# A change to a kernel

A Trainium2 kernel in raw Bass. Each change is traced through the code before it is run; then its result is given, and at the end why.

## The inputs

From the reference program:

~~~python
kernel_name = 'mk_macaron_d1_jaxref_r4_07f131'
~~~

The reference program's inputs, by name, type and shape:

~~~text
L0_attn_x: float32 [4, 1024, 256]
L0_attn_ln1_w: float32 [256]
L0_attn_ln2_w: float32 [256]
L0_attn_wq: float32 [256, 256]
L0_attn_wk: float32 [256, 256]
L0_attn_wv: float32 [256, 256]
L0_attn_wo: float32 [256, 256]
L0_attn_wi: float32 [256, 16]
L0_attn_bi: float32 [16]
L0_attn_wf: float32 [256, 16]
L0_attn_bf: float32 [16]
L0_attn_w_gate: float32 [256, 704]
L0_attn_w_up: float32 [256, 704]
L0_attn_w_down: float32 [704, 256]
L0_ffn_gate_W: float32 [8, 256]
L0_ffn_gate_b: float32 [8]
L0_ffn_wi_W: float32 [1024, 256]
L0_ffn_wi_b: float32 [1024]
L0_ffn_wo_W: float32 [256, 1024]
L0_ffn_wo_b: float32 [256]
L0_ffn_lora_A: float32 [8, 4, 256]
L0_ffn_lora_B: float32 [8, 1024, 4]
~~~

## The kernel

This version passes the check below. Parts that the changes do not touch are left out, as marked.

~~~python
import numpy as np
import concourse.bass as bass
import concourse.mybir as mybir
from concourse.alu_op_type import AluOpType as ALU
P = 128
N_SEQ, SEQ, D = 4, 1024, 256
TILES = 4
BLOCK = TILES * P
BLOCKS = N_SEQ * SEQ // BLOCK
DC = D // P
F = 1024
FT = F // P
E, R = 8, 4
ER = E * R
GW = E + ER
H, HD = 16, 16
HV = HD + 1
HH = P // HD
I = 704
IT = -(-I // P)
KI = D + 2 * H
QUAD = 4
NQ = H // QUAD
# ... lines 24 to 30 left out
class Signal:
    def __init__(self, sem, per, step=1):
        self.sem, self.per, self.step = sem, per, step
    def at(self, run, count):
        value = (run * self.per + count) * self.step
# ... lines 36 to 71 stand in the diff
    with ctx:
        def sb(name, shape, dt=F32):
            return ctx.enter_context(nc.sbuf_tensor(name, shape, dt))
        def sig(name, per=1, step=1):
            return Signal(ctx.enter_context(nc.semaphore(name)), per, step)
        ident = sb("ident", [P, P])
        ident4 = sb("ident4", [P, QUAD * P])
        headmask = sb("headmask", [P, DC * HH * HV])
        headsel = sb("headsel", [H, DC, P])
        prio = sb("prio", [P, TILES, E])
        zeros = sb("zeros", [H, P])
# ... lines 83 to 85 left out
        wi_h, wi_l = pair("wi", [P, DC, F])
        wo_h, wo_l = pair("wo", [P, FT, D])
        wq_h, wq_l = pair("wq", [P, DC, D])
        wkv_h, wkv_l = pair("wkv", [P, DC, KI + D])
        wao_h, wao_l = pair("wao", [P, DC, D])
        wgu_h, wgu_l = pair("wgu", [P, DC, 2 * I])
        wd_h, wd_l = pair("wd", [P, IT, D])
# ... lines 93 to 95 left out
        half_wo_b = sb("half_wo_b", [P, D])
        gate_bias = sb("gate_bias", [P, 2 * H])
        ln1 = sb("ln1", [P, DC])
        ln2 = sb("ln2", [P, DC])
# ... lines 100 to 107 left out
        xT = sb("xT", [P, DC, BLOCK])
        xT_h, xT_l = pair("xT", [P, DC, BLOCK])
# ... lines 110 to 118 left out
        fT = narrow[0:H].rearrange("h (j t) -> h j t", j=TILES)
        fTz = narrow[32:32 + H].rearrange("h (j t) -> h j t", j=TILES)
        u_hi = narrow[2 * ER:LS]
        r_h = sb("r_h", [P, 2, BLOCK], F32R)
        r_l = sb("r_l", [P, 2, BLOCK], F32R)
# ... lines 124 to 129 left out
        hT_h, hT_l = pair("hT", [P, DC, BLOCK])
# ... lines 131 to 140 left out
        decay = sb("decay", [P, TILES * H + DC * TILES])
# ... lines 142 to 152 left out
        yT_h, yT_l = pair("yT", [P, DC, P])
        th, gm = pt[:, 0], pt[:, 1]
        m_h = sb("m_h", [P, 2, BLOCK], F32R)
        m_l = sb("m_l", [P, 2, BLOCK], F32R)
        wo_b = y[:, 0]
        psum = [ctx.enter_context(nc.psum_tensor(f"bank{n}", [P, 512], F32)) for n in range(8)]
        T, U, A = psum[0:2], psum[2:4], psum[4:8]
        parts_d = nc.dram_tensor("parts_scratch", (2, 3, H, HD, BLOCK), BF16).ap()
        f_d = nc.dram_tensor("f_scratch", (TILES, NQ, QUAD * P), F32).ap()
        s_const = sig("const_loaded", 1, 16)
# ... lines 163 to 172 left out
        f_tr, f_x32, f_xh, f_xl = sig("f_tr", DC), sig("f_x32", DC), sig("f_xh", DC), sig("f_xl", DC)
        f_route, f_sel, f_u = sig("f_route"), sig("f_sel", 6), sig("f_u", 3)
        f_uT, f_uh, f_ul = sig("f_uT"), sig("f_uh", 2), sig("f_ul")
        f_up, f_rh, f_rl, f_dn, f_y = sig("f_up", FT), sig("f_rh", FT), sig("f_rl", FT), sig("f_dn", FT), sig("f_y", TILES)
        a_stats, a_mean, a_small = sig("a_stats", 2 * TILES), sig("a_mean", 11), sig("a_small", 7)
        a_pow = sig("a_pow", 3)
        a_z, a_h, a_xc, a_xx = sig("a_z", TILES), sig("a_h", 2 * TILES), sig("a_xc"), sig("a_xx")
        a_tr, a_hh, a_hl = sig("a_tr", 2 * DC), sig("a_hh", 2 * DC), sig("a_hl", 2 * DC)
        a_q, a_q32 = sig("a_q", DC), sig("a_q32", DC)
        a_pa, a_r1, a_pb, a_pc = sig("a_pa", 2 * DC), sig("a_r1", 2 * DC), sig("a_pb", 2 * DC), sig("a_pc", 2 * DC)
        a_kv, a_k32, a_g, a_clip = sig("a_kv", 2 * TILES), sig("a_k32", TILES), sig("a_g", TILES), sig("a_clip", TILES)
        a_i, a_tf, a_v, a_f = sig("a_i", TILES), sig("a_tf", TILES), sig("a_v", TILES), sig("a_f", TILES)
        a_kT, a_fT, a_fTs, a_cum = sig("a_kT", DC), sig("a_fT"), sig("a_fTs", 2), sig("a_cum", TILES)
        a_dT, a_dec = sig("a_dT"), sig("a_dec")
        d_parts = sig("d_parts", 2 * 3 * DC, 16)
# ... lines 188 to 190 left out
        a_D, a_S, a_P, a_wv, a_O = (sig(n, TILES * NQ) for n in ("a_D", "a_S", "a_P", "a_wv", "a_O"))
        a_oi, a_t1, a_o, a_den, a_y = sig("a_oi", TILES), sig("a_t1", TILES), sig("a_o", TILES), sig("a_den", 3 * TILES), sig("a_y", TILES)
        a_state, a_cm, a_cb = sig("a_state", TILES), sig("a_cm", TILES), sig("a_cb", 2 * TILES + 2)
        a_yT, a_yh, a_yl, a_wo, a_x2 = (sig(n, TILES) for n in ("a_yT", "a_yh", "a_yl", "a_wo", "a_x2"))
        a_gu, a_th, a_m1, a_m, a_mh, a_ml, a_md = sig("a_gu", 2 * IT), sig("a_th", IT), sig("a_m1", IT), sig("a_m", IT), sig("a_mh", IT), sig("a_ml", IT), sig("a_md", IT)
# ... lines 196 to 198 left out
        early = [(z, a["wi"][0:P], wi_h[:, 0], wi_l[:, 0]), (xc, a["wi"][P:D], wi_h[:, 1], wi_l[:, 1]),
                 (x_mid, a["lora"], lora_b[0:LS2], None),
                 (hn, woT[:, 0:half_ft], wo_h[:, 0:half_ft], wo_l[:, 0:half_ft]),
                 (q32, woT[:, half_ft:FT], wo_h[:, half_ft:FT], wo_l[:, half_ft:FT])]
        n_early_lo = len(early) + 1
        wgu_in = [(a["wgu"][c * P:(c + 1) * P].unsqueeze(1), wgu_h[:, c:c + 1], wgu_l[:, c:c + 1], ln2[:, c:c + 1], 1.0)
                  for c in range(DC)]
        rows_of = lambda name: a[name].rearrange("(c p) n -> p c n", p=P)
        last_rows = I - (IT - 1) * P
        late = [(rows_of("wq"), wq_h, wq_l, ln1, 1.0), (rows_of("wkv"), wkv_h, wkv_l, ln1, 1.0),
                (rows_of("wao"), wao_h, wao_l, None, 1.0), *wgu_in,
                (a["wd"][0:(IT - 1) * P].rearrange("(c p) n -> p c n", p=P), wd_h[:, 0:IT - 1], wd_l[:, 0:IT - 1], None, 0.5),
                (a["wd"][(IT - 1) * P:I].unsqueeze(1), wd_h[0:last_rows, IT - 1:IT], wd_l[0:last_rows, IT - 1:IT], None, 0.5)]
        def late_stage(n):
            hi = late[n][1]
            rows, c, cols = hi.shape
            return arena[0:rows, n % 2, 0:c * cols].rearrange("p (c n) -> p c n", c=c)
        consts = [(ident[:], a["ident"]), (ident4[:], a["ident4"]), (headmask[:], a["headmask"]),
# ... lines 217 to 221 left out
                  (ln1[:], a["ln1"]), (ln2[:], a["ln2"])]
        def flat(ap):
            return ap.rearrange("p a b -> p (a b)") if len(ap.shape) == 3 else ap
        def held(engine, value):
            return value if isinstance(value, int) else engine.snap(value)
        def ffn1_run(b):
# ... lines 228 to 241 stand in the diff
            play(1, None, 0, 1, 2)
            with engine.Fori(2, BLOCKS) as t:
                play(t, t * 2 - 2, t - 1, t * 2 - 1, t * 2)
            play(BLOCKS, 2 * BLOCKS - 2, BLOCKS - 1, None, 2 * BLOCKS - 1)
            play(BLOCKS + 1, 2 * BLOCKS - 1, None, None, None)
        block = ctx.enter_context(nc.Block())
        @block.sync
        def _(sp):
            def load_x(b):
                sp.dma_start(x_in[:], a["x"][bass.ds(b, 1)].rearrange("a j p d -> p (a j) d")).then_inc(s_xin.sem, 16)
            sp.dma_start(x_in[:], a["x"][0].rearrange("j p d -> p j d")).then_inc(s_xin.sem, 16)
            for n, (stage, src, hi, lo) in enumerate(early):
                dst = stage[0:hi.shape[0]]
                if len(src.shape) == 2:
                    dst = flat(dst)
                sp.dma_start(dst, src).then_inc(s_early[n].sem, 16)
                if n == 0:
                    for to, of in consts:
                        sp.dma_start(to, of).then_inc(s_const.sem, 16)
            for n, (src, hi, lo, _, _) in enumerate(late):
                sp.wait_ge(s_late_lo.sem, s_late_lo.at(0, n - 1))
                sp.dma_start(late_stage(n), src).then_inc(s_late[n % 2].sem, 16)
            def load(run, b, first, k):
                if isinstance(b, int) and b == 0:
                    return
                value = held(sp, f_y.at(ffn1_run(b - 1), TILES))
                sp.wait_ge(s_const.sem, s_const.at(len(consts), 0))
                sp.wait_ge(f_y.sem, value)
                load_x(b)
            def fin(run, b, first, k):
                if not first:
                    value = held(sp, f_y.at(run, TILES))
                    sp.wait_ge(s_const.sem, s_const.at(len(consts), 0))
                    sp.wait_ge(f_y.sem, value)
                    sp.dma_start(out[bass.ds(b, 1)].rearrange("a j p d -> p (a j) d"), x_out[:]).then_inc(s_xout.sem, 16)
            def store_parts(b, u):
                for n, (sem, part) in enumerate(((a_pa, pa), (a_pb, pb), (a_pc, pc))):
                    sp.wait_ge(sem.sem, sem.at(b, DC * (u + 1)))
                    for m in range(DC):
                        sp.dma_start(parts_d[u, n, m * HH:(m + 1) * HH].rearrange("h e t -> (h e) t"), part[:, m]
                                     ).then_inc(d_parts.sem, 16)
            def q(b, m):
                if m == DC - 1:
# ... lines 285 to 291 stand in the diff
                    sp.wait_ge(a_S.sem, a_S.at(b - 1, TILES * NQ))
                for u, (dst, order) in enumerate(((qs, (0, 0, 1, 1, 0, 2)), (ks, (0, 1, 0, 1, 2, 0)))):
                    for slot, n in enumerate(order):
                        src = parts_d[u, n, :, :, half * (BLOCK // 2):(half + 1) * (BLOCK // 2)]
                        sp.dma_start(dst[slot * HD:(slot + 1) * HD], src.rearrange("h e t -> e h t")).then_inc(d_stack.sem, 16)
            def load_f(b, u):
                j, g = divmod(u, NQ)
                value = held(sp, d_f.at(b, NQ))
                sp.wait_ge(s_const.sem, s_const.at(len(consts), 0))
                sp.wait_ge(d_f.sem, value)
                sp.wait_ge(a_P.sem, a_P.at(b, u - NQ + 1))
                sp.wait_ge(a_wv.sem, a_wv.at(b, u - NQ + 1))
                sp.dma_start(dm[:, g], f_d[j, g].partition_broadcast(P)).then_inc(d_fb[g].sem, 16)
            def fT_(b, k):
                store_parts(b, 1)
                sp.wait_ge(a_fTs.sem, a_fTs.at(b, 1))
                for g in range(NQ):
                    sp.wait_ge(d_fb[g].sem, d_fb[g].at(b - 1, TILES))
                for g in range(NQ):
                    sp.dma_start(f_d[:, g].rearrange("j (h t) -> h j t", h=QUAD), fTz[QUAD * g:QUAD * (g + 1)]).then_inc(d_f.sem, 16)
                for u in range(NQ):
                    load_f(b, u)
            def mix(b, u):
                if u + NQ < TILES * NQ:
                    load_f(b, u + NQ)
            schedule(sp, {"f_load": load, "f_fin": fin, "a_q": q, "a_fT": fT_, "a_stack": load_stack, "a_mix": mix})
            sp.wait_ge(s_xout.sem, s_xout.at(BLOCKS, 0))
        @block.gpsimd
        def _(pool):
            nc.gpsimd.memset(minus_half[:], -0.5).then_inc(s_setup.sem, 1)
            def split_late():
                pool.wait_ge(s_const.sem, s_const.at(len(consts), 0))
                pool.wait_ge(s_early_lo.sem, s_early_lo.at(n_early_lo, 0))
                scaled = 0
                for n, (src, hi, lo, factors, const) in enumerate(late):
                    s = late_stage(n)
                    pool.wait_ge(s_late[n % 2].sem, s_late[n % 2].at(n // 2 + 1, 0))
                    if factors is not None:
# ... lines 330 to 333 left out
                    elif const != 1.0:
# ... lines 335 to 340 left out
            def ln(run, b, first, k):
                if isinstance(run, int) and run == 0:
                    pool.wait_ge(s_setup.sem, s_setup.at(n_setup, 0))
                pool.wait_ge(f_var.sem, f_var.at(run, 1))
                nc.gpsimd.tensor_tensor(f_rs[:], f_ve[:], minus_half[:], ALU.pow).then_inc(f_rstd.sem, 1)
                pool.wait_ge(f_xn.sem, f_xn.at(run, TILES))
# ... lines 347 to 352 stand in the diff
                nc.gpsimd.tensor_tensor(a_sm[:, 1], a_sm[:, 0], minus_half[:], ALU.pow).then_inc(a_pow.sem, 1)
                pool.wait_ge(a_small.sem, a_small.at(b, 6))
                nc.gpsimd.tensor_tensor(a_sm[:, 2], a_sm[:, 0], minus_half[:], ALU.pow).then_inc(a_pow.sem, 1)
                nc.gpsimd.tensor_copy(xc[:], x_mid[:]).then_inc(a_xc.sem, 1)
            def split(b, u):
                for m in range(DC):
                    n = DC * u + m
                    pool.wait_ge(a_pb.sem, a_pb.at(b, n + 1))
                    nc.gpsimd.tensor_tensor(pc[:, m], r1[:, m], pb[:, m], ALU.subtract).then_inc(a_pc.sem, 1)
            def mix(b, u):
                j, g = divmod(u, NQ)
                pool.wait_ge(a_D.sem, a_D.at(b, u + 1))
                if j:
                    pool.wait_ge(a_state.sem, a_state.at(b, j))
                else:
                    pool.wait_ge(a_state.sem, a_state.at(b - 1, TILES))
                w = dm[:, g].rearrange("p (h t) -> p h t", h=QUAD)[:, :, P - 1:P].to_broadcast([P, QUAD, HV])
                heads = slice(QUAD * g, QUAD * (g + 1))
                pool.wait_ge(a_v.sem, a_v.at(b, j + 1))
                nc.gpsimd.tensor_tensor(wv[:, heads], vp[:, j, heads], w, ALU.mult).then_inc(a_wv.sem, 1)
            def aln2(b, k):
# ... lines 374 to 376 left out
                nc.gpsimd.tensor_tensor(xc[:], xc[:], z[:], ALU.add).then_inc(a_xx.sem, 1)
            def gu(b, i):
                rows = P if i < IT - 1 else last_rows
                pool.wait_ge(a_mh.sem, a_mh.at(b, i + 1))
                if i > 1:
# ... lines 382 to 388 stand in the diff
            act.wait_ge(s_const.sem, s_const.at(len(consts), 0))
            nc.scalar.mul(half_wo_b[:], wo_b, 0.5).then_inc(s_setup.sem, 1)
            for n, (stage, src, hi, lo) in enumerate(early):
                act.wait_ge(s_early[n].sem, s_early[n].at(1, 0))
                nc.scalar.copy(flat(hi), flat(stage[0:hi.shape[0]])).then_inc(s_early_hi.sem, 1)
                if lo is None:
                    act.wait_ge(s_early_lo.sem, s_early_lo.at(n + 1, 0))
                    nc.scalar.copy(hi[LS:LS + 1], flat(stage[LS:LS + 1])).then_inc(s_early_hi.sem, 1)
# ... lines 397 to 404 stand in the diff
                act.wait_ge(f_uT.sem, f_uT.at(run, 1))
                nc.scalar.copy(u_st[0:2 * ER], T[1][0:2 * ER]).then_inc(f_uh.sem, 1)
                act.wait_ge(f_ul.sem, f_ul.at(run - 1, 1))
                nc.scalar.copy(u_hi.bitcast(F32R), T[1][2 * ER:LS]).then_inc(f_uh.sem, 1)
            def relu(run, b, first, f):
                act.wait_ge(f_up.sem, f_up.at(run, f + 1))
                act.wait_ge(f_dn.sem, f_dn.at(run, f - 1))
                nc.scalar.activation(r_h[:, f % 2], U[f % 2][:], ACT.Relu).then_inc(f_rh.sem, 1)
            def atr(b, k):
                for c in range(DC):
                    act.wait_ge(a_tr.sem, a_tr.at(b, c + 1))
                    act.wait_ge(a_gu.sem, a_gu.at(b - 1, 2 * IT))
                    nc.scalar.copy(hT_h[:, c], A[c][:]).then_inc(a_hh.sem, 1)
            def atr2(b, k):
                for c in range(DC):
                    act.wait_ge(a_tr.sem, a_tr.at(b, DC + c + 1))
                    act.wait_ge(a_kv.sem, a_kv.at(b, 2 * TILES))
                    nc.scalar.copy(hT_h[:, c], A[c][:]).then_inc(a_hh.sem, 1)
            def q(b, m):
                act.wait_ge(a_q.sem, a_q.at(b, m + 1))
                act.wait_ge(a_oi.sem, a_oi.at(b - 1, TILES))
                nc.scalar.copy(q32[:, m], A[2 + m][:]).then_inc(a_q32.sem, 1)
                act.wait_ge(d_parts.sem, d_parts.at(b - 1, 6 * DC))
                nc.scalar.copy(pa[:, m], A[2 + m][:]).then_inc(a_pa.sem, 1)
                second_part(b, m)
            def second_part(b, n):
                act.wait_ge(a_r1.sem, a_r1.at(b, n + 1))
                nc.scalar.copy(pb[:, n % DC], r1[:, n % DC]).then_inc(a_pb.sem, 1)
            def kv(b, j):
# ... lines 434 to 441 left out
            def kT(b, k):
# ... lines 443 to 458 left out
            def yT_(b, j):
# ... lines 460 to 465 left out
            def gu(b, i):
                rows = P if i < IT - 1 else last_rows
# ... lines 468 to 476 left out
        def _(dve):
# ... lines 478 to 507 left out
            def ln(run, b, first, k):
# ... lines 509 to 524 left out
            def tr(run, b, first, k):
                for c in range(DC):
                    dve.wait_ge(f_xh.sem, f_xh.at(run, c + 1))
                    v.tensor_tensor(xT_l[:, c], T[c][:], xT_h[:, c].bitcast(F32), ALU.subtract).then_inc(f_xl.sem, 1)
            def gate(run, b, first, k):
# ... lines 530 to 550 left out
            def lora(run, b, first, k):
# ... lines 552 to 558 left out
            def fin(run, b, first, k):
# ... lines 560 to 567 left out
            def aln(b, k):
# ... lines 569 to 589 left out
                for j in range(TILES):
                    dve.wait_ge(a_z.sem, a_z.at(b, j + 1))
                    v.tensor_scalar(hn[:, j], z[:, j], a_sm[:, 2, j:j + 1], None, ALU.mult).then_inc(a_h.sem, 1)
            def atr(b, k, n=0):
                for c in range(DC):
                    dve.wait_ge(a_hh.sem, a_hh.at(b, n + c + 1))
                    v.tensor_tensor(hT_l[:, c], A[c][:], hT_h[:, c].bitcast(F32), ALU.subtract).then_inc(a_hl.sem, 1)
            def q(b, m):
                dve.wait_ge(a_pa.sem, a_pa.at(b, m + 1))
                dve.wait_ge(a_pc.sem, a_pc.at(b, 0))
                v.tensor_tensor(r1[:, m], A[2 + m][:], pa[:, m], ALU.subtract).then_inc(a_r1.sem, 1)
            def kv(b, j):
                dve.wait_ge(a_k32.sem, a_k32.at(b, j + 1))
                dve.wait_ge(a_tf.sem, a_tf.at(b, 0))
                v.tensor_tensor(g32[:, j], A[0][:, D:D + 2 * H], gate_bias[:], ALU.add).then_inc(a_g.sem, 1)
                dve.wait_ge(a_g.sem, a_g.at(b, j + 1))
                v.tensor_scalar(g32[:, j, 0:H], g32[:, j, 0:H], -10.0, 10.0, ALU.max, ALU.min).then_inc(a_clip.sem, 1)
                dve.wait_ge(a_i.sem, a_i.at(b, j + 1))
                dve.wait_ge(a_kv.sem, a_kv.at(b, 2 * j + 2))
                v.tensor_tensor(vp[:, j, :, 0:HD], A[1][:, 0:D].rearrange("p (h d) -> p h d", h=H),
                                vp[:, j, :, HD:HV].to_broadcast([P, H, HD]), ALU.mult).then_inc(a_v.sem, 1)
                dve.wait_ge(a_tf.sem, a_tf.at(b, j + 1))
                v.tensor_scalar(fg[:, j], fg[:, j], 0.5, 0.5, ALU.mult, ALU.add).then_inc(a_f.sem, 1)
            def kT(b, k):
                for m in range(DC):
                    dve.wait_ge(a_pa.sem, a_pa.at(b, DC + m + 1))
                    dve.wait_ge(a_pc.sem, a_pc.at(b, m + 1))
                    v.tensor_tensor(r1[:, m], A[2 + m][:], pa[:, m], ALU.subtract).then_inc(a_r1.sem, 1)
            def fT_(b, k):
                dve.wait_ge(a_fTs.sem, a_fTs.at(b, 2))
# ... lines 620 to 638 stand in the diff
                dve.wait_ge(a_o.sem, a_o.at(b, j + 1))
                v.tensor_scalar(den[:, 0], o1[:, :, HD], 1.0, None, ALU.max).then_inc(a_den.sem, 1)
                dve.wait_ge(a_den.sem, a_den.at(b, 3 * j + 1))
# ... lines 642 to 645 left out
                if j > 1:
                    dve.wait_ge(a_yT.sem, a_yT.at(b, j - 1))
                else:
# ... lines 649 to 654 stand in the diff
                for m in range(DC):
                    last = TILES * H + m * TILES + j
                    v.scalar_tensor_tensor(cb[:, m], cb[:, m], decay[:, last:last + 1], cm[:, m], ALU.mult, ALU.add
                                           ).then_inc(a_cb.sem, 1)
                dve.wait_ge(a_cb.sem, a_cb.at(b, 2 * j + 2))
                if j == TILES - 1:
                    v.tensor_scalar(flat(cb[:]), flat(cb[:]), keep[:, 0:1], None, ALU.mult).then_inc(a_cb.sem, 1)
                    v.tensor_scalar(keep[:], keep[:], -1.0, 1.0, ALU.mult, ALU.add).then_inc(a_cb.sem, 1)
            def yT_(b, j):
                dve.wait_ge(a_yh.sem, a_yh.at(b, j + 1))
                v.tensor_tensor(flat(yT_l[:]), A[0][:, 0:D], flat(yT_h[:]).bitcast(F32), ALU.subtract).then_inc(a_yl.sem, 1)
            def wo(b, j):
                dve.wait_ge(a_wo.sem, a_wo.at(b, j + 1))
                v.tensor_tensor(z[:, j], A[0][:, D:2 * D], z[:, j], ALU.add).then_inc(a_x2.sem, 1)
            def aln2(b, k):
# ... lines 670 to 676 left out
                v.tensor_tensor(a_mv[:, 2], a_st[:, :, 2], a_st[:, :, 5], ALU.add).then_inc(a_mean.sem, 1)
                dve.wait_ge(a_mean.sem, a_mean.at(b, 8))
                v.tensor_tensor(a_mv[:, 3], a_mv[:, 0], a_mv[:, 1], ALU.add).then_inc(a_mean.sem, 1)
                dve.wait_ge(a_mean.sem, a_mean.at(b, 9))
                v.tensor_scalar(a_mv[:, 5], a_mv[:, 2], 1.0 / D, 1e-6, ALU.mult, ALU.add).then_inc(a_mean.sem, 1)
                dve.wait_ge(a_mean.sem, a_mean.at(b, 11))
                v.scalar_tensor_tensor(a_sm[:, 3], a_mv[:, 3], 0.5, a_mv[:, 5], ALU.mult, ALU.add).then_inc(a_small.sem, 1)
                dve.wait_ge(a_pow.sem, a_pow.at(b, 3))
                dve.wait_ge(a_tr.sem, a_tr.at(b, DC))
                dve.wait_ge(a_pc.sem, a_pc.at(b, 2 * DC))
                for j in range(TILES):
                    v.tensor_scalar(hn[:, j], z[:, j], a_sm[:, 4, j:j + 1], None, ALU.mult).then_inc(a_h.sem, 1)
            def gu(b, i):
                rows = P if i < IT - 1 else last_rows
                dve.wait_ge(a_th.sem, a_th.at(b, i + 1))
                dve.wait_ge(a_ml.sem, a_ml.at(b, i))
                v.scalar_tensor_tensor(gm[:rows], th[:rows], 1.0, A[2][:rows], ALU.add, ALU.mult).then_inc(a_m1.sem, 1)
                dve.wait_ge(a_m1.sem, a_m1.at(b, i + 1))
                dve.wait_ge(a_gu.sem, a_gu.at(b, 2 * i + 2))
                v.tensor_tensor(gm[:rows], A[3][:rows], gm[:rows], ALU.mult).then_inc(a_m.sem, 1)
            def mfin(b, k):
                dve.wait_ge(a_md.sem, a_md.at(b, IT))
                dve.wait_ge(a_xx.sem, a_xx.at(b, 1))
                dve.wait_ge(s_xout.sem, s_xout.at(b, 0))
                for j in range(TILES):
                    v.tensor_tensor(x_out[:, j], A[j // 2][:, (j % 2) * D:(j % 2 + 1) * D], xc[:, j], ALU.add
                                    ).then_inc(a_x3.sem, 1)
            dve.wait_ge(s_setup.sem, s_setup.at(n_setup, 0))
# ... lines 705 to 756 stand in the diff
                    pe.wait_ge(f_ul.sem, f_ul.at(run, 1))
# ... lines 758 to 768 stand in the diff
                else:
# ... lines 770 to 787 stand in the diff
                for n, (lo_col, hi_col) in enumerate(((0, KI), (KI, KI + D))):
                    if n:
# ... lines 790 to 811 stand in the diff
                pe.wait_ge(a_cum.sem, value)
# ... lines 813 to 822 stand in the diff
                if u < 2:
                    pe.wait_ge(a_r1.sem, a_r1.at(b, 2 * DC))
                else:
                    pe.wait_ge(a_P.sem, a_P.at(b, u - 1))
                t = slice((j % 2) * P, (j % 2 + 1) * P)
# ... lines 828 to 834 stand in the diff
                if u == 0:
                    pe.wait_ge(a_fTs.sem, a_fTs.at(b, 2))
                elif g == 0:
                    pe.wait_ge(a_x2.sem, a_x2.at(b, j))
                for n in range(QUAD):
# ... lines 840 to 846 stand in the diff
                pe.wait_ge(a_cb.sem, a_cb.at(b, 2 * j))
# ... lines 848 to 874 stand in the diff
                    pe.wait_ge(a_P.sem, a_P.at(b, TILES * NQ))
# ... lines 876 to 898 stand in the diff
    g = {name: np.asarray(v) for name, v in inputs.items()}
    att = lambda name: g["L0_attn_" + name]
    ffn = lambda name: g["L0_ffn_" + name]
    cat = np.concatenate
    lora = ffn("lora_B").transpose(0, 2, 1).reshape(ER, F)
    bias = ffn("wi_b")[None]
    head = np.arange(P) // HD
    arrays = {
        "x": att("x").reshape(BLOCKS, TILES, P, D),
        "wi": ffn("wi_W").T, "wo": ffn("wo_W").T,
        "lora": cat([lora, lora, lora, bias, bias]),
        "wq": att("wq"), "wkv": cat([att("wk"), att("wi"), att("wf"), att("wv")], axis=1), "wao": att("wo"),
        "wgu": cat([att("w_gate"), att("w_up")], axis=1), "wd": att("w_down"),
        "route_w": cat([ffn("gate_W"), ffn("lora_A").reshape(ER, D)]).T,
        "route_b": ffn("gate_b"), "wo_b": ffn("wo_b"), "gate_bias": cat([att("bi"), att("bf")]),
        "ln1": att("ln1_w").reshape(DC, P).T, "ln2": att("ln2_w").reshape(DC, P).T,
        "ident": np.eye(P, dtype=np.float32), "ident4": np.tile(np.eye(P, dtype=np.float32), (1, QUAD)),
        "headmask": np.tile(np.repeat(head[:, None] == np.arange(HH), HV, axis=1), (1, DC)).astype(np.float32),
        "headsel": np.stack([np.arange(H)[:, None] == head + m * HH for m in range(DC)], axis=1).astype(np.float32),
# ... lines 918 to 922 left out
    out = nc.dram_tensor("out", (BLOCKS, TILES, P, D), F32, kind="ExternalOutput").ap()
# ... lines 924 to 926 left out
~~~

## The check

Each version is built for the chip and then run in the instruction-level simulator with its race detector on. The run must end, and the outputs must be finite and agree with the reference within bounds. A version can fail by a data race, a semaphore race, a deadlock, NaN or inf, wrong values, a read of memory that it has not written, or a refusal by the build. The simulator fills memory that was never written with NaN and refuses most reads of bytes that still belong to an earlier tile.

## Change 1, to the kernel above

~~~diff
--- before.py
+++ after.py
@@ -36,36 +36,27 @@
         return max(value, 0) if isinstance(value, int) else value
 def iteration(ffn2, att, ffn1, ffn2_next):
     present = {"2": ffn2, "a": att, "1": ffn1, "n": ffn2_next}
-    steps = ["1 load", "2 tr", "a ln", "2 gate", "a tr", "2 up 0", "a q 0", "2 lora", "a q 1", "2 up 1", "2 act 0",
-             "a kv 0", "2 act 1", "2 down 0", "2 up 2", "a kv 1", "2 act 2", "2 down 1", "2 up 3", "a kv 2", "2 act 3",
-             "2 down 2", "2 up 4", "a kv 3", "2 act 4", "2 down 3", "a kT", "a fT", "2 up 5", "1 ln", "2 act 5",
-             "a decay", "a stack 0", "2 down 4", "2 up 6", "2 act 6", "2 down 5", "2 up 7", "2 act 7", "2 down 6",
-             "2 down 7", "2 fin", "1 tr"]
-    steps += ["1 gate", "1 up 0", "1 lora", "1 up 1"]
-    for j in range(TILES):
-        u = NQ * j
-        steps += [f"a score {u}", f"a score {u + 1}"]
-        if j:
-            steps += [f"a yT {j - 1}", f"1 act {j}", f"a wo {j - 1}", f"1 down {j}"]
-        else:
-            steps += [f"1 act {j}", f"1 down {j}"]
-        steps += [f"a mix {u}", f"a score {u + 2}", f"a mix {u + 1}", f"a score {u + 3}", f"a mix {u + 2}",
-                  f"1 up {j + 2}", f"a mix {u + 3}", f"a carry {j}"]
-        if j == 1:
-            steps += ["a stack 1"]
-    steps += [f"1 act {TILES}", f"a yT {TILES - 1}", f"1 down {TILES}", f"a wo {TILES - 1}", "1 act 5", "a ln2",
-              "1 up 6", "1 down 5", "1 act 6", "a tr2"]
-    for i in range(IT):
-        steps += [f"a gu {i}"]
-        if i == 0:
-            steps += ["1 up 7", "1 act 7"]
-        if i:
-            steps += [f"a mdown {i - 1}"]
-    steps += ["1 down 6", f"a mdown {IT - 1}", "a mfin", "n ln", "1 down 7", "1 fin"]
-    for text in steps:
-        stage, step, *k = text.split()
-        if present[stage]:
-            yield stage, step, int(k[0]) if k else 0
+    order = """
+        1 load; 2 tr; 2 up 0; 2 up 1 & 2 gate; a ln; 2 lora; 2 act 0; 2 up 2; 2 act 1; 2 down 0; 2 up 3; 2 act 2; a tr; 2 down 1;
+        2 up 4; 2 act 3; a q 0; 2 down 2; a q 1; 2 act 4; a kv 0; 2 down 3; 2 up 5; a kv 1; 2 act 5; 2 down 4; a kv 2;
+        2 up 6; a kv 3; 2 act 6; 2 down 5; a kT; a fT; 2 up 7; a decay; 2 act 7; a stack 0; 1 ln; 2 down 6; a scan 0; a scan 1;
+        2 down 7; 2 fin; 1 tr; a scan 2; a scan 3; a carry 0; 1 up 0; a score 0; a score 1; 1 up 1 & 1 gate;
+        a mix 0 & 1 lora; a score 2; 1 act 0; a mix 1 & 1 up 2; a score 3; a mix 2 & 1 act 1; a mix 3 & 1 down 0; a scan 4; a state 0;
+        a sum 0; a scan 5; a score 4; a score 5; 1 up 3; a yT 0; a carry 1; 1 act 2; 1 down 1;
+        a wo 0; a scan 6; 1 up 4;
+        a mix 4 & 1 act 3; a score 6; a scan 7; a mix 5 & 1 down 2; a score 7; a stack 1; a mix 6; a mix 7; a state 1; a sum 1;
+        a scan 8; a scan 9; a score 8; a score 9; 1 up 5; a yT 1; a carry 2; 1 act 4; 1 down 3; a wo 1;
+        a scan 10; a mix 8; a score 10; a scan 11; a mix 9 & 1 down 4; a score 11; a mix 10; a mix 11; a state 2; a sum 2;
+        a scan 12; a scan 13; a score 12; a score 13; 1 up 6; a yT 2; a carry 3; 1 act 5; 1 down 5; a wo 2;
+        a mix 12; a scan 14; a score 14; a mix 13 & 1 up 7; a scan 15; a score 15; a mix 14 & 1 act 6; a mix 15; a state 3; a sum 3;
+        1 down 6; a yT 3; 1 act 7; a wo 3; a ln2; 1 down 7; 1 fin; a tr2;
+        a gu 0; a gu 1; a mdown 0; a gu 2; a mdown 1; a gu 3; a mdown 2; a gu 4; a mdown 3; a gu 5; a mdown 4;
+        a mdown 5; a mfin; n ln"""
+    for group in order.split(";"):
+        steps = [step.split() for step in group.split("&")]
+        steps = [(stage, name, int(k[0]) if k else 0) for stage, name, *k in steps if present[stage]]
+        if steps:
+            yield steps
 def build(nc, a, out):
     from contextlib import ExitStack
     ctx = ExitStack()
@@ -228,14 +219,15 @@
             return 0 if isinstance(b, int) and b == 0 else b * 2 - 1
         def schedule(engine, steps):
             def play(t, run2, att, run1, run_next):
-                for stage, step, k in iteration(run2 is not None, att is not None, run1 is not None, run_next is not None):
-                    f = steps.get(("a_" if stage == "a" else "f_") + step)
-                    if f and stage == "a":
-                        f(att, k)
-                    elif f:
-                        f(*{"1": (run1, t, True), "2": (run2, t - 2, False), "n": (run_next, t - 1, False)}[stage], k)
-                    if t is first and step == "ln" and "setup" in steps:
+                runs = {"1": (run1, t, True), "2": (run2, t - 2, False), "n": (run_next, t - 1, False), "a": (att,)}
+                for group in iteration(run2 is not None, att is not None, run1 is not None, run_next is not None):
+                    named = [(steps.get(("a_" if stage == "a" else "f_") + name), stage, k) for stage, name, k in group]
+                    running = [step(*runs[stage], k) for step, stage, k in named if step]
+                    while running:
+                        running = [step for step in running if step is not None and next(step, ended) is not ended]
+                    if t is first and group[0][1] == "ln" and "setup" in steps:
                         steps["setup"]()
+            ended = object()
             first = 0
             play(first, None, None, 0, None)
             first = None
@@ -285,7 +277,9 @@
                     sp.wait_ge(d_stack.sem, d_stack.at(b - 1, 2 * 2 * SLOTS))
                     store_parts(b, 0)
             def load_stack(b, half):
-                sp.wait_ge(d_parts.sem, d_parts.at(b, 2 * 3 * DC))
+                value = held(sp, d_parts.at(b, 2 * 3 * DC))
+                sp.wait_ge(s_const.sem, s_const.at(len(consts), 0))
+                sp.wait_ge(d_parts.sem, value)
                 if half:
                     sp.wait_ge(a_S.sem, a_S.at(b, TILES * NQ // 2))
                 else:
@@ -347,6 +341,13 @@
                 x = x_in if first else x_out
                 bias = half_wo_b[:].unsqueeze(1).to_broadcast([P, TILES, D])
                 nc.gpsimd.tensor_tensor(x[:], x[:], bias, ALU.add).then_inc(f_xb.sem, 1)
+            def tr(run, b, first, k):
+                pool.wait_ge(f_route.sem, f_route.at(run - 1, 1))
+                for c in range(DC):
+                    pool.wait_ge(f_xh.sem, f_xh.at(run, c + 1))
+                    pool.wait_ge(f_xl.sem, f_xl.at(run, c + 1))
+                    nc.gpsimd.tensor_tensor(xT[:, c], xT_h[:, c].bitcast(F32), xT_l[:, c].bitcast(F32), ALU.add
+                                            ).then_inc(f_x32.sem, 1)
             def aln(b, k):
                 pool.wait_ge(a_x3.sem, a_x3.at(b - 1, TILES))
                 pool.wait_ge(a_small.sem, a_small.at(b, 1))
@@ -382,7 +383,7 @@
                     pool.wait_ge(a_md.sem, a_md.at(b, i - 1))
                 nc.gpsimd.tensor_tensor(m_l[:rows, i % 2], gm[:rows], m_h[:rows, i % 2].bitcast(F32), ALU.subtract
                                         ).then_inc(a_ml.sem, 1)
-            schedule(pool, {"setup": split_late, "f_ln": ln, "a_ln": aln, "a_q": lambda b, m: split(b, 0) if m else None,
+            schedule(pool, {"setup": split_late, "f_ln": ln, "f_tr": tr, "a_ln": aln, "a_q": lambda b, m: split(b, 0) if m else None,
                             "a_kT": lambda b, k: split(b, 1), "a_mix": mix, "a_ln2": aln2, "a_gu": gu})
         @block.scalar
         def _(act):
@@ -397,8 +398,6 @@
             def tr(run, b, first, k):
                 for c in range(DC):
                     act.wait_ge(f_tr.sem, f_tr.at(run, c + 1))
-                    act.wait_ge(f_route.sem, f_route.at(run - 1, 1))
-                    nc.scalar.copy(xT[:, c], T[c][:]).then_inc(f_x32.sem, 1)
                     act.wait_ge(f_up.sem, f_up.at(run - 1, FT))
                     nc.scalar.copy(xT_h[:, c], T[c][:]).then_inc(f_xh.sem, 1)
             def lora(run, b, first, k):
@@ -620,19 +619,22 @@
                 dve.wait_ge(a_dT.sem, a_dT.at(b, 0))
                 for j in range(TILES):
                     v.tensor_tensor_scan(cumT[:, j], fT[:, j], zeros[:], 1.0, ALU.mult, ALU.add).then_inc(a_cum.sem, 1)
-            def score(b, u):
+            def scan(b, u):
                 j, g = divmod(u, NQ)
                 dve.wait_ge(d_fb[g].sem, d_fb[g].at(b, j + 1))
                 v.tensor_tensor_scan(dm[:, g], dm[:, g], ident4[:], 0.0, ALU.mult, ALU.add).then_inc(a_D.sem, 1)
+            def score(b, u):
+                g = u % NQ
                 dve.wait_ge(a_D.sem, a_D.at(b, u + 1))
                 dve.wait_ge(a_S.sem, a_S.at(b, u + 1))
                 dve.wait_ge(a_O.sem, a_O.at(b, u - 1))
                 v.tensor_tensor(pt[:, u % 2], A[2 + u % 2][:], dm[:, g], ALU.mult).then_inc(a_P.sem, 1)
+            heads = lambda bank: bank[:, 0:H * HV].rearrange("p (h d) -> p h d", h=H)
             def carry(b, j):
-                heads = lambda bank: bank[:, 0:H * HV].rearrange("p (h d) -> p h d", h=H)
                 dve.wait_ge(a_oi.sem, a_oi.at(b, j + 1))
                 cum = decay[:, j * H:(j + 1) * H].unsqueeze(2).to_broadcast([P, H, HV])
                 v.tensor_tensor(o1[:], heads(A[1]), cum, ALU.mult).then_inc(a_t1.sem, 1)
+            def sum_(b, j):
                 dve.wait_ge(a_t1.sem, a_t1.at(b, j + 1))
                 dve.wait_ge(a_O.sem, a_O.at(b, NQ * (j + 1)))
                 v.tensor_tensor(o1[:], heads(A[0]), o1[:], ALU.add).then_inc(a_o.sem, 1)
@@ -649,6 +651,7 @@
                     dve.wait_ge(a_yT.sem, a_yT.at(b, 0))
                 v.tensor_tensor(y[:, j % 2].rearrange("p (h d) -> p h d", h=H), o1[:, :, 0:HD],
                                 den[:, 2].unsqueeze(2).to_broadcast([P, H, HD]), ALU.mult).then_inc(a_y.sem, 1)
+            def state(b, j):
                 dve.wait_ge(a_state.sem, a_state.at(b, j + 1))
                 v.tensor_tensor(flat(cm[:]), A[1][:, 0:DC * HH * HV], headmask[:], ALU.mult).then_inc(a_cm.sem, 1)
                 dve.wait_ge(a_cm.sem, a_cm.at(b, j + 1))
@@ -705,52 +708,62 @@
             dve.wait_ge(s_const.sem, s_const.at(len(consts), 0))
             schedule(dve, {"setup": split_early, "f_ln": ln, "f_tr": tr, "f_gate": gate, "f_lora": lora, "f_act": relu,
                            "f_fin": fin, "a_ln": aln, "a_tr": atr, "a_q": q, "a_kv": kv, "a_kT": kT, "a_fT": fT_,
-                           "a_score": score, "a_carry": carry, "a_yT": yT_, "a_wo": wo, "a_ln2": aln2,
+                           "a_scan": scan, "a_score": score, "a_carry": carry, "a_sum": sum_, "a_state": state, "a_yT": yT_,
+                           "a_wo": wo, "a_ln2": aln2,
                            "a_tr2": lambda b, k: atr(b, k, DC), "a_gu": gu, "a_mfin": mfin})
         @block.tensor
         def _(pe):
             def product(dst, left, right, first=True, last=True, **more):
                 (lh, ll), (rh, rl) = left, right
                 nc.tensor.matmul(dst, lh, rh, start=first, stop=False, **more)
+                yield
                 nc.tensor.matmul(dst, ll, rh, start=False, stop=False, **more)
+                yield
                 return nc.tensor.matmul(dst, lh, rl, start=False, stop=last, **more)
-            def tiles(j, width=D):
-                return slice((j % 2) * width, (j % 2 + 1) * width)
+            def tiles(j):
+                return slice((j % 2) * D, (j % 2 + 1) * D)
             def tr(run, b, first, k):
                 pe.wait_ge(f_y.sem, f_y.at(run - 1, TILES))
                 for c in range(DC):
                     for j in range(TILES):
                         pe.wait_ge(f_xn.sem, f_xn.at(run, j + 1))
                         done = nc.tensor.transpose(T[c][:, j * P:(j + 1) * P], xn[:, j, c * P:(c + 1) * P], ident[:])
-                    done.then_inc(f_tr.sem, 1)
+                        if j == TILES - 1:
+                            done.then_inc(f_tr.sem, 1)
+                        yield
             def gate(run, b, first, k):
                 pe.wait_ge(f_x32.sem, f_x32.at(run, DC))
-                pe.wait_ge(f_xl.sem, f_xl.at(run, DC))
                 for j in range(TILES):
                     for c in range(DC):
                         done = nc.tensor.matmul(T[0][:, j * GW:(j + 1) * GW], xT[:, c, j * P:(j + 1) * P], route_w[:, c],
                                                 start=c == 0, stop=c == DC - 1)
-                done.then_inc(f_route.sem, 1)
+                        if j == TILES - 1 and c == DC - 1:
+                            done.then_inc(f_route.sem, 1)
+                        yield
             def up(run, b, first, f):
                 if isinstance(run, int) and run == 0 and f == 0:
                     pe.wait_ge(s_early_hi.sem, s_early_hi.at(len(early) + 1, 0))
                     pe.wait_ge(s_early_lo.sem, s_early_lo.at(n_early_lo, 0))
-                pe.wait_ge(f_xl.sem, f_xl.at(run, DC))
                 pe.wait_ge(f_rl.sem, f_rl.at(run, f - 1))
                 cols = slice(f * P, (f + 1) * P)
                 for c in range(DC):
-                    product(U[f % 2][:], (wi_h[:, c, cols], wi_l[:, c, cols]), (xT_h[:, c], xT_l[:, c]), c == 0, False)
+                    pe.wait_ge(f_xl.sem, f_xl.at(run, c + 1))
+                    yield from product(U[f % 2][:], (wi_h[:, c, cols], wi_l[:, c, cols]), (xT_h[:, c], xT_l[:, c]), c == 0, False)
+                    yield
             def lora(run, b, first, k):
                 pe.wait_ge(f_u.sem, f_u.at(run, 3))
                 pe.wait_ge(f_xl.sem, f_xl.at(run, DC))
                 for j in range(TILES):
                     done = nc.tensor.transpose(T[1][0:LS, j * P:(j + 1) * P], flat(u_rep[:, j]), ident[:])
-                done.then_inc(f_uT.sem, 1)
+                    if j == TILES - 1:
+                        done.then_inc(f_uT.sem, 1)
+                    yield
             def act_(run, b, first, f):
                 pe.wait_ge(f_ul.sem, f_ul.at(run, 1))
                 pe.wait_ge(f_uh.sem, f_uh.at(run, 1))
                 nc.tensor.matmul(U[f % 2][:], lora_b[0:LS2, f * P:(f + 1) * P], u_st[0:LS2], start=False, stop=True
                                  ).then_inc(f_up.sem, 1)
+                yield
             def down(run, b, first, f):
                 if f == 0:
                     pe.wait_ge(f_u.sem, f_u.at(run, 3))
@@ -758,11 +771,12 @@
                 pe.wait_ge(f_rl.sem, f_rl.at(run, f + 1))
                 for j in range(TILES):
                     t = slice(j * P, (j + 1) * P)
-                    done = product(T[j // 2][:, tiles(j)], (r_h[:, f % 2, t], r_l[:, f % 2, t]), (wo_h[:, f], wo_l[:, f]),
-                                   f == 0 and j % 2 == 0, f == FT - 1, skip_group_check=True)
-                done.then_inc(f_dn.sem, 1)
+                    done = yield from product(T[j // 2][:, tiles(j)], (r_h[:, f % 2, t], r_l[:, f % 2, t]), (wo_h[:, f], wo_l[:, f]),
+                                              f == 0 and j % 2 == 0, f == FT - 1, skip_group_check=True)
+                    if j == TILES - 1:
+                        done.then_inc(f_dn.sem, 1)
+                    yield
             def atr(b, k, n=0):
-                pe.wait_ge(a_h.sem, a_h.at(b, TILES * (2 if n else 1)))
                 if n:
                     pe.wait_ge(a_x2.sem, a_x2.at(b, TILES))
                     pe.wait_ge(a_cb.sem, a_cb.at(b, 2 * TILES))
@@ -770,18 +784,23 @@
                     pe.wait_ge(a_x3.sem, a_x3.at(b - 1, TILES))
                 for c in range(DC):
                     for j in range(TILES):
+                        pe.wait_ge(a_h.sem, a_h.at(b, TILES * (2 if n else 1)))
                         done = nc.tensor.transpose(A[c][:, j * P:(j + 1) * P], hn[:, j, c * P:(c + 1) * P], ident[:])
-                    done.then_inc(a_tr.sem, 1)
+                        if j == TILES - 1:
+                            done.then_inc(a_tr.sem, 1)
+                        yield
             def q(b, m):
                 if isinstance(b, int) and b == 0 and m == 0:
                     pe.wait_ge(s_late_lo.sem, s_late_lo.at(len(late), 0))
-                pe.wait_ge(a_hl.sem, a_hl.at(b, DC))
                 pe.wait_ge(a_m.sem, a_m.at(b - 1, IT))
                 cols = slice(m * P, (m + 1) * P)
                 for c in range(DC):
-                    done = product(A[2 + m][:], (wq_h[:, c, cols], wq_l[:, c, cols]), (hT_h[:, c], hT_l[:, c]),
-                                   c == 0, c == DC - 1)
-                done.then_inc(a_q.sem, 1)
+                    pe.wait_ge(a_hl.sem, a_hl.at(b, c + 1))
+                    done = yield from product(A[2 + m][:], (wq_h[:, c, cols], wq_l[:, c, cols]), (hT_h[:, c], hT_l[:, c]),
+                                              c == 0, c == DC - 1)
+                    if c == DC - 1:
+                        done.then_inc(a_q.sem, 1)
+                    yield
             def kv(b, j):
                 pe.wait_ge(a_g.sem, a_g.at(b, j))
                 t = slice(j * P, (j + 1) * P)
@@ -790,22 +809,28 @@
                         pe.wait_ge(a_v.sem, a_v.at(b, j))
                         pe.wait_ge(a_hl.sem, a_hl.at(b, DC))
                     for c in range(DC):
-                        done = product(A[n][:, 0:hi_col - lo_col], (hT_h[:, c, t], hT_l[:, c, t]),
-                                       (wkv_h[:, c, lo_col:hi_col], wkv_l[:, c, lo_col:hi_col]), c == 0, c == DC - 1)
-                    done.then_inc(a_kv.sem, 1)
+                        done = yield from product(A[n][:, 0:hi_col - lo_col], (hT_h[:, c, t], hT_l[:, c, t]),
+                                                  (wkv_h[:, c, lo_col:hi_col], wkv_l[:, c, lo_col:hi_col]), c == 0, c == DC - 1)
+                        if c == DC - 1:
+                            done.then_inc(a_kv.sem, 1)
+                        yield
             def kT(b, k):
                 pe.wait_ge(a_k32.sem, a_k32.at(b, TILES))
                 for m in range(DC):
                     pe.wait_ge(a_r1.sem, a_r1.at(b, m + 1))
                     for j in range(TILES):
                         done = nc.tensor.transpose(A[2 + m][:, j * P:(j + 1) * P], k32[:, j, m * P:(m + 1) * P], ident[:])
-                    done.then_inc(a_kT.sem, 1)
+                        if j == TILES - 1:
+                            done.then_inc(a_kT.sem, 1)
+                        yield
             def fT_(b, k):
                 pe.wait_ge(a_f.sem, a_f.at(b, TILES))
                 pe.wait_ge(a_g.sem, a_g.at(b, TILES))
                 for j in range(TILES):
                     done = nc.tensor.transpose(A[0][0:H, j * P:(j + 1) * P], fg[:, j], ident[:])
-                done.then_inc(a_fT.sem, 1)
+                    if j == TILES - 1:
+                        done.then_inc(a_fT.sem, 1)
+                    yield
             def dec(b, k):
                 value = held(pe, a_cum.at(b, TILES))
                 pe.wait_ge(s_const.sem, s_const.at(len(consts), 0))
@@ -813,10 +838,13 @@
                 pe.wait_ge(a_v.sem, a_v.at(b, TILES))
                 for j in range(TILES):
                     nc.tensor.transpose(A[1][:, j * H:(j + 1) * H], cumT[:, j], ident[0:H, 0:H])
+                    yield
                 for m in range(DC):
                     at = TILES * H + m * TILES
                     done = nc.tensor.matmul(A[1][:, at:at + TILES], headsel[:, m], cumT[:, :, P - 1], start=True, stop=True)
-                done.then_inc(a_dT.sem, 1)
+                    if m == DC - 1:
+                        done.then_inc(a_dT.sem, 1)
+                    yield
             def score(b, u):
                 j, g = divmod(u, NQ)
                 pe.wait_ge(d_stack.sem, d_stack.at(b, 2 * SLOTS * (j // 2 + 1)))
@@ -828,7 +856,9 @@
                 for n in range(QUAD):
                     h = QUAD * g + n
                     done = nc.tensor.matmul(A[2 + u % 2][:, n * P:(n + 1) * P], ks[:, h, t], qs[:, h, t], start=True, stop=True)
-                done.then_inc(a_S.sem, 1)
+                    if n == QUAD - 1:
+                        done.then_inc(a_S.sem, 1)
+                    yield
             def mix(b, u):
                 j, g = divmod(u, NQ)
                 pe.wait_ge(a_P.sem, a_P.at(b, u + 1))
@@ -840,7 +870,9 @@
                     h = QUAD * g + n
                     done = nc.tensor.matmul(A[0][:, h * HV:(h + 1) * HV], pt[:, u % 2, n * P:(n + 1) * P], vp[:, j, h],
                                             start=True, stop=True)
-                done.then_inc(a_O.sem, 1)
+                    if n == QUAD - 1:
+                        done.then_inc(a_O.sem, 1)
+                    yield
             def carry(b, j):
                 if j == 0:
                     pe.wait_ge(a_dec.sem, a_dec.at(b, 1))
@@ -848,27 +880,35 @@
                 t = slice(j * P, (j + 1) * P)
                 for m in range(DC):
                     done = nc.tensor.matmul(A[1][:, m * HH * HV:(m + 1) * HH * HV], q32[:, m, t], cb[:, m], start=True, stop=True)
-                done.then_inc(a_oi.sem, 1)
+                    if m == DC - 1:
+                        done.then_inc(a_oi.sem, 1)
+                    yield
+            def state(b, j):
                 pe.wait_ge(a_t1.sem, a_t1.at(b, j + 1))
                 pe.wait_ge(a_wv.sem, a_wv.at(b, NQ * (j + 1)))
                 for m in range(DC):
                     done = nc.tensor.matmul(A[1][:, m * HH * HV:(m + 1) * HH * HV], k32[:, j, m * P:(m + 1) * P],
                                             flat(wv[:, m * HH:(m + 1) * HH]), start=True, stop=True)
-                done.then_inc(a_state.sem, 1)
+                    if m == DC - 1:
+                        done.then_inc(a_state.sem, 1)
+                    yield
             def yT_(b, j):
                 pe.wait_ge(a_y.sem, a_y.at(b, j + 1))
                 pe.wait_ge(a_o.sem, a_o.at(b, j + 1))
                 for c in range(DC):
                     done = nc.tensor.transpose(A[0][:, c * P:(c + 1) * P], y[:, j % 2, c * P:(c + 1) * P], ident[:])
-                done.then_inc(a_yT.sem, 1)
+                    if c == DC - 1:
+                        done.then_inc(a_yT.sem, 1)
+                    yield
             def wo(b, j):
                 pe.wait_ge(a_yl.sem, a_yl.at(b, j + 1))
                 for c in range(DC):
-                    done = product(A[0][:, D:2 * D], (yT_h[:, c], yT_l[:, c]), (wao_h[:, c], wao_l[:, c]), c == 0, c == DC - 1)
-                done.then_inc(a_wo.sem, 1)
+                    done = yield from product(A[0][:, D:2 * D], (yT_h[:, c], yT_l[:, c]), (wao_h[:, c], wao_l[:, c]), c == 0, c == DC - 1)
+                    if c == DC - 1:
+                        done.then_inc(a_wo.sem, 1)
+                    yield
             def gu(b, i):
                 rows = P if i < IT - 1 else last_rows
-                pe.wait_ge(a_hl.sem, a_hl.at(b, 2 * DC))
                 if i:
                     pe.wait_ge(a_m.sem, a_m.at(b, i))
                 else:
@@ -876,23 +916,29 @@
                 for n in range(2):
                     cols = slice(n * I + i * P, n * I + i * P + rows)
                     for c in range(DC):
-                        done = product(A[2 + n][:rows], (wgu_h[:, c, cols], wgu_l[:, c, cols]), (hT_h[:, c], hT_l[:, c]),
-                                       c == 0, c == DC - 1)
-                    done.then_inc(a_gu.sem, 1)
+                        pe.wait_ge(a_hl.sem, a_hl.at(b, DC + c + 1))
+                        done = yield from product(A[2 + n][:rows], (wgu_h[:, c, cols], wgu_l[:, c, cols]), (hT_h[:, c], hT_l[:, c]),
+                                                  c == 0, c == DC - 1)
+                        if c == DC - 1:
+                            done.then_inc(a_gu.sem, 1)
+                        yield
             def mdown(b, i):
                 rows = P if i < IT - 1 else last_rows
                 pe.wait_ge(a_ml.sem, a_ml.at(b, i + 1))
                 for j in range(TILES):
                     t = slice(j * P, (j + 1) * P)
-                    done = product(A[j // 2][:, tiles(j)], (m_h[:rows, i % 2, t], m_l[:rows, i % 2, t]),
-                                   (wd_h[:rows, i], wd_l[:rows, i]), i == 0 and j % 2 == 0, i == IT - 1, skip_group_check=True)
-                done.then_inc(a_md.sem, 1)
+                    done = yield from product(A[j // 2][:, tiles(j)], (m_h[:rows, i % 2, t], m_l[:rows, i % 2, t]),
+                                              (wd_h[:rows, i], wd_l[:rows, i]), i == 0 and j % 2 == 0, i == IT - 1,
+                                              skip_group_check=True)
+                    if j == TILES - 1:
+                        done.then_inc(a_md.sem, 1)
+                    yield
             pe.wait_ge(s_const.sem, s_const.at(len(consts), 0))
             pe.wait_ge(s_setup.sem, s_setup.at(n_setup, 0))
             schedule(pe, {"f_tr": tr, "f_gate": gate, "f_up": up, "f_lora": lora, "f_act": act_, "f_down": down,
                           "a_tr": atr, "a_q": q, "a_kv": kv, "a_kT": kT, "a_fT": fT_, "a_decay": dec, "a_score": score,
-                          "a_mix": mix, "a_carry": carry, "a_yT": yT_, "a_wo": wo, "a_tr2": lambda b, k: atr(b, k, DC),
-                          "a_gu": gu, "a_mdown": mdown})
+                          "a_mix": mix, "a_carry": carry, "a_state": state, "a_yT": yT_, "a_wo": wo,
+                          "a_tr2": lambda b, k: atr(b, k, DC), "a_gu": gu, "a_mdown": mdown})
 def kernel(**inputs):
     from concourse import bacc
     from concourse.bass_utils import run_bass_kernel_spmd
~~~

### Trace

1. Hunks in order.
- `iteration`: the step list becomes a string of groups. `a score` splits into `scan`/`score`, and `a carry` into `carry`/`sum`/`state`.
- `play`: PE steps become generators interleaved within a group.
- SP `load_stack`: the `d_parts` threshold is snapped, and an `s_const` wait sits in front.
- Pool gains `tr`, which writes `xT` and increments `f_x32`. ACT `tr` loses that copy and the `f_route` wait.
- DVE: `scan`, `score`, `carry`, `sum_`, `state` (`dm`, `pt`, `o1`, `cm`, `cb`, A[0], A[1]).
- PE: every step yields. `gate` drops its `f_xl` wait. `up`, `q` and `gu` wait per c. `atr` moves `a_h` inside its loop. `state` splits off `carry`.

2. Generator mechanics. Non-PE steps return None and run in full when the list is built; `step is not None` drops them. `ended` is bound before the first `play`. A PE call only creates a generator, and `next` then emits up to a yield. Could `then_inc` land on the wrong matmul? `product` returns its third matmul without yielding after it, and `done.then_inc` follows at once, so no other generator comes between. Setup fires on `group[0][1] == "ln"`; in the first play only stage 1 survives, so `1 ln` triggers it. The mechanics hold.

3. New Pool op. Its operands `xT_h`, `xT_l` and `xT` are all SBUF, which GpSimd may access; PSUM it may not. RAW: it waits `f_xh` and `f_xl` at c+1. WAR on `xT`: `f_route.at(run - 1, 1)` is the last gate's final matmul; for run 0 the value is 0. WAR on `xT_h`: ACT's next run waits `f_up.at(run - 1, FT)`. That count needs PE `act_ 7`, behind `gate` in the PE queue, and gate waits `f_x32.at(run, DC)`. So Pool's read is finished. `xT_l` is rewritten only after the next `f_xh`, hence later still. The counter has one incrementing engine.

4. Gate without `f_xl`. Gate overwrites T[0], which ACT and DVE read in `tr`. Both `f_x32` increments follow Pool's waits for `f_xl` 1 and 2, and DVE's `f_xl` follows ACT's `f_xh`. The bank is drained. `lora` keeps `f_xl` at DC for T[1]. Is hi+lo accurate enough for routing? `xT_l` holds the rounded residual, so the sum is close to the original; the printed lines show no coarse loss.

5. Startup. Pool now runs `split_late` before its first `tr`. Its printed waits are `s_const`, `s_early_lo` and `s_late`; SP's late loads wait only on `s_late_lo`. None needs a gate. Lines 330-340 are left out, so nothing is claimed of them.

6. Scan/score by hand. Scan 4 needs `load_f(4)`, issued by SP at mix 0 after `a_P` 1 and `a_wv` 1; score 0 is earlier. Scan 6 needs mix 2's load after `a_P` 3, and score 2 is earlier. Scan 8 needs mix 4: `a_P` 5 (score 4) and `a_wv` 5, where Pool waits `a_state` 1; `a state 0` stands before mix 4. SP then meets `stack 1`, wanting `a_S` 8, after score 7, which needs `a_P` 6: available. Scan 12 needs mix 8 and state 1. Scan 15 needs mix 11, already placed. The slot `dm[:, g]` is reloaded only after both of its readers.

7. `pt` and A[2..3]. Score u on DVE waits `a_O` u-1. Score 2 follows mix 0, score 3 mix 1, score 6 mix 4, score 7 mix 5, score 10 mix 8, score 15 mix 13. PE score u waits `a_P` u-1 from u = 2 on, always an earlier DVE step. No cycle appears.

8. A[1]: carry, state, carry. `carry 0` now precedes the scores; PE still waits `a_dec` 1 and `a_cb` 0. DVE reads A[1] and gives `a_t1`; PE `state` waits it plus `a_wv` 4. DVE `state` reads A[1] and gives `a_cm` and two `a_cb`. PE `carry 1` waits `a_cb` 2. For j = 3, `carry 3` waits 6. `cb` is rewritten only after DVE's `a_oi` wait. Bank and buffer stay ordered.

9. `o1` and A[0]. Does DVE `carry 1` overwrite `o1` while `sum 0` still reads it? The order is sum 0, yT 0, carry 1. DVE `yT_` waits `a_yh` 1, which comes through PE `yT_` waiting `a_y` 1, so the read is complete. The same order holds for j = 1 and 2. A[0]: PE `yT_` waits `a_o`, `wo` waits `a_yl`, and mix 4 waits `a_x2` 1, with `wo 0` placed before. Closed by those waits.

10. FFN order, run 1. `up 2` needs `f_rl` 1 (act 0, earlier); `up 3` act 1; `up 7` act 5. Relu 2 needs `f_dn` 1: `down 0` stands before `act 2`. Act 3 needs down 1, act 4 down 2, act 6 down 4, act 7 down 5; all earlier. `down f` waits `f_rl` f+1, and act f always precedes it. Stage 2: act 4 after down 2, act 5 after down 3, act 7 after down 5. It holds.

11. Interleaved groups and PSUM. Pairs such as `mix 5 & down 2` use A[0] against T[0..1]; `up 1 & gate` uses U[1] against T[0]; `mix 14 & act 6` uses A[0] against U[0]. The Trainium skill page on PSUM says `first_mm` clears bits over a bank's written quadrants; no pair shares a bank, so interleaving cannot clear the partner's partial sums. T[0] under `down` starts once, at f = 0 and even j.

12. Per-c waits. `q` waits `a_hl` 1 then 2, and `a_q` follows both, so `kv 0` writes A[0] after the drains. `gu` waits DC+1 then DC+2; `mdown 0` writes A[0..1] after `a_ml` 1, which lies past both. `atr` waits `a_h` before every transpose, ahead of each read.

13. `1 fin` now precedes `mfin`. It rewrites `x_mid`, which Pool copies into `xc` in `aln`, and formerly `a_xx` in mfin came first. What orders it now? DVE `kT` waits `a_pc`, whose Pool instruction stands behind the `xc` copy, and the skill makes each Q7 core FIFO. DVE's own uses up to `a_z` are waited in DVE `aln`. Lines 560-567 of `fin` are left out. `n ln` moves later still, after mfin's writes of `x_out`.

14. `gm`/`th` alias `pt`. `gu 0` stands behind mix 15 in the PE queue, and matmuls complete in program order, so `a_gu` implies that `pt` is read.

15. SP `load_stack`: the threshold `d_parts.at(b, 12)` is the full total of that block, so partial DMA counts cannot satisfy it. Half 1 waits `a_S` 8, past half 0's completion.

16. Weighing. Every moved producer was found ahead of its consumer, and no unordered pair turned up in printed lines. The riskiest new access is Pool's read of `xT_h`/`xT_l` against the next run's overwrite, closed by `pe.wait_ge(f_x32.sem, f_x32.at(run, DC))` ahead of the `f_up` increments. The residual risk is an alias or a wait in left-out lines, most likely a race around `1 fin`. The forecast is that the version passes.

Verdict before the run: it passes the check (chance of passing: 77 in 100).

### Result

The version passed the check.

## Why change 1 passed

A near version deadlocked:

~~~text
DeadlockException: Deadlock detected!
simulate(): machine quiescent with 17 timeline(s) still parked — deadlock:
  Core 0: DVE waits for an instruction of its own.
  The program has branches, so an instruction said to be still to come may never run.
  Core 0: DVE is stuck at I-2148 (EventSemaphore, just before kernel.py:629): a_D (Sem175) is 5 and must be >= 6. DVE I-2155 (TensorScalarPtr, kernel.py:623) would add 1, but comes 4 instructions after this wait, on the same engine; 42 more instructions would add to it.
[cut]
~~~

From that version to this one:

~~~diff
--- before.py
+++ after.py
@@ -42,11 +42,11 @@
         2 up 6; a kv 3; 2 act 6; 2 down 5; a kT; a fT; 2 up 7; a decay; 2 act 7; a stack 0; 1 ln; 2 down 6; a scan 0; a scan 1;
         2 down 7; 2 fin; 1 tr; a scan 2; a scan 3; a carry 0; 1 up 0; a score 0; a score 1; 1 up 1 & 1 gate;
-        a mix 0 & 1 lora; a score 2; 1 act 0; a mix 1 & 1 up 2; a score 3; a mix 2 & 1 act 1; a state 0;
-        a mix 3 & 1 down 0; a scan 4; a sum 0; a score 4; a score 5; 1 up 3; a yT 0; a carry 1; a scan 5; 1 act 2; 1 down 1;
+        a mix 0 & 1 lora; a score 2; 1 act 0; a mix 1 & 1 up 2; a score 3; a mix 2 & 1 act 1; a mix 3 & 1 down 0; a scan 4; a state 0;
+        a sum 0; a scan 5; a score 4; a score 5; 1 up 3; a yT 0; a carry 1; 1 act 2; 1 down 1;
         a wo 0; a scan 6; 1 up 4;
-        a mix 4 & 1 act 3; a score 6; a mix 5 & 1 down 2; a score 7; a stack 1; a scan 7; a mix 6; a mix 7; a state 1; a sum 1;
-        a scan 8; a score 8; a score 9; 1 up 5; a yT 1; a carry 2; a scan 9; 1 act 4; 1 down 3; a wo 1;
-        a scan 10; a mix 8; a score 10; a mix 9 & 1 down 4; a score 11; a scan 11; a mix 10; a mix 11; a state 2; a sum 2;
-        a scan 12; a score 12; a score 13; a scan 13; 1 up 6; a yT 2; a carry 3; 1 act 5; 1 down 5; a wo 2;
+        a mix 4 & 1 act 3; a score 6; a scan 7; a mix 5 & 1 down 2; a score 7; a stack 1; a mix 6; a mix 7; a state 1; a sum 1;
+        a scan 8; a scan 9; a score 8; a score 9; 1 up 5; a yT 1; a carry 2; 1 act 4; 1 down 3; a wo 1;
+        a scan 10; a mix 8; a score 10; a scan 11; a mix 9 & 1 down 4; a score 11; a mix 10; a mix 11; a state 2; a sum 2;
+        a scan 12; a scan 13; a score 12; a score 13; 1 up 6; a yT 2; a carry 3; 1 act 5; 1 down 5; a wo 2;
         a mix 12; a scan 14; a score 14; a mix 13 & 1 up 7; a scan 15; a score 15; a mix 14 & 1 act 6; a mix 15; a state 3; a sum 3;
         1 down 6; a yT 3; 1 act 7; a wo 3; a ln2; 1 down 7; 1 fin; a tr2;
@@ -278,5 +278,7 @@
                     store_parts(b, 0)
             def load_stack(b, half):
-                sp.wait_ge(d_parts.sem, d_parts.at(b, 2 * 3 * DC))
+                value = held(sp, d_parts.at(b, 2 * 3 * DC))
+                sp.wait_ge(s_const.sem, s_const.at(len(consts), 0))
+                sp.wait_ge(d_parts.sem, value)
                 if half:
                     sp.wait_ge(a_S.sem, a_S.at(b, TILES * NQ // 2))
~~~

The easiest place to break is DVE's own order. `score` waits `a_D.at(b, u + 1)`, and only `scan` increments `a_D`, on the same engine. DVE replays the `order` string, so `a scan u` must stand before `a score u`; otherwise the wait blocks the instruction that would satisfy it. The rule comes from the code and the message; SBUF and PSUM placement play no part.

The passing order keeps it for all 16 units. The critical case is `a sum 0; a scan 5; a score 4; a score 5`: scans 0 to 5 are issued before score 5, so `a_D` can reach 6.

The near version has `a scan 4; a sum 0; a score 4; a score 5; 1 up 3; a yT 0; a carry 1; a scan 5`. The message fits: `a_D` "is 5 and must be >= 6", since scans 0 to 4 are done and score 5 needs 6. I-2155, "on the same engine" and later, is likely scan 5. The same inversion stands there for units 7, 9, 11 and 13 (not run, as DVE stops at 5). Moving each of these five scans before its score removes them. The diff also moves `a state 0` behind mix 3 and gives `load_stack` a snapped threshold behind an `s_const` wait; neither touches `a_D`. `load_f` can supply scan 5 there: it waits `a_P` 2 and `a_wv` 2, which come from score 1 and Pool's mix 1.

The trace in hindsight. The forecast was right. Steps 6 and 7 decided it, but they tested the loads into `dm`, the `a_P` waits and the `a_O` waits; neither stated that `a scan u` precedes `a score u`, the `a_D` pair that hung the near version. Step 16's "Every moved producer was found ahead of its consumer" therefore claims more than was written down, and it ranks Pool's read of `xT_h`/`xT_l` as the riskiest access. No recounted number is false. Step 13 rests on left-out lines: `fin` (its `x_mid` write is assumed) and part of `aln`. Step 9's `a_yh` link, step 5's setup and step 14's `th` writer also rest partly on lines not printed. The pass settles the residual race doubt around `1 fin` for the simulator only; the chip is not run.

To carry over. When one step is split into a producer and a consumer that both run on one in-order engine, check in the new order, for every index, that the producer stands before the consumer's wait.
